# A change to a kernel

A Trainium2 kernel in raw Bass. Each change is traced through the code before it is run; then its result is given, and at the end why.

## The kernel

This version passes the check below. Parts that the changes do not touch are left out, as marked.

~~~python
import concourse.bass as bass
from concourse import mybir
from contextlib import ExitStack
P = 128
G = 16
GE = G * P
SLOTS = 3
RING = 6
QUAD = 4
QUADS = G // QUAD
NT = 125
BANK = 512
BIG = 1e30
C_IN = 128
HID = 64
ROW1 = HID + 2
HEADS = 8
HD = C_IN // HEADS
# ... lines 19 to 38 left out
    where, at = {}, 0
# ... lines 40 to 43 left out
def build(nc, t, out):
    fp32, i32 = mybir.dt.float32, mybir.dt.int32
    ALU, ACT, AX = mybir.AluOpType, mybir.ActivationFunctionType, mybir.AxisListType
    DVE_ONLY, SP_ONLY = (mybir.EngineType.DVE,), (mybir.EngineType.SP,)
    ds = bass.ds
    N = t["x"].shape[0]
    E = t["src"].shape[0]
    NCH, NG = chunk_counts(E)
    EP = NCH * P
    NW = N + P
    assert NG >= 2 * SLOTS
    _, CONST = constants()
# ... lines 56 to 77 left out
    def sbuf(ctx, name, shape, dt=fp32):
        return ctx.enter_context(nc.sbuf_tensor(f"{name}_{ctx.number}", list(shape), dt))
    def psum(ctx, name, shape):
        return ctx.enter_context(nc.psum_tensor(f"{name}_{ctx.number}", list(shape), fp32))
    def sem(ctx, name):
        ctx.semaphores.append(nc.alloc_semaphore(f"{name}_{ctx.number}"))
        return ctx.semaphores[-1]
    def wait(eng, semaphore, value):
        if not isinstance(value, int) or value > 0:
            eng.wait_ge(semaphore, value)
# ... lines 88 to 92 left out
    def spread(ap, *dims):
        return bass.AP(ap.tensor, ap.offset, [list(ap.ap[0]), *[list(d) for d in dims]])
    def over_partitions(ap, n):
        return bass.AP(ap.tensor, ap.offset, [[0, n], *[list(d) for d in ap.ap]])
    def groups_loop(eng, body):
        for g in range(NG):
            body(g, g % SLOTS)
# ... lines 100 to 124 left out
    def uses(g, slot):
        return g // SLOTS if isinstance(g, int) else (g - slot) // SLOTS
# ... lines 127 to 144 left out
    acc = sbuf(whole, "acc", [P, 2, NW])
    src_idx = sbuf(whole, "src_idx", [P, NCH], i32)
    def const(name, rows=P, cols=None):
        at, n = CONST[name]
        return consts[0:rows, at:at + (cols or n)]
    ident, iota, ones = const("ident"), const("iota"), const("ones")
# ... lines 151 to 211 left out
    def prepare_and_first():
# ... lines 213 to 216 left out
        UNITS = [(group, part) for group in range(len(GROUPS)) for part in range(3)]
# ... lines 218 to 221 left out
        with Phase() as ctx:
# ... lines 223 to 264 left out
            with nc.Block() as block:
                @block.sync
                def _(sp):
# ... lines 268 to 305 left out
                    def store_structure(n):
                        a, b = GROUPS[n].start, GROUPS[n].stop
                        chunks = lambda ap: ap[a * P:b * P].rearrange("(t c) -> c t", c=P)
# ... lines 309 to 313 left out
                    def store_unit(u):
                        n, part = UNITS[u]
# ... lines 316 to 341 left out
                def _(dve):
# ... lines 343 to 358 left out
                    def scale(i):
# ... lines 360 to 367 left out
                    done = [0]
# ... lines 369 to 391 left out
                    def unit_out(u):
                        n, part = UNITS[u]
# ... lines 394 to 436 left out
                def _(pe):
# ... lines 438 to 455 left out
                    def turn_unit(u):
                        n, part = UNITS[u]
# ... lines 458 to 469 left out
    def nodes_second():
        TURNS = N // TURN
        with Phase() as ctx:
# ... lines 473 to 476 left out
            bias = sbuf(ctx, "bias", [NT, HID])
# ... lines 478 to 486 left out
            weights_in, bias_in, w_turned, w_T_copied, to_scores_made, weights_ready, ones_set = (
                sem(ctx, n) for n in ("weights_in", "bias_in", "w_turned", "w_T_copied", "to_scores_made", "weights_ready", "ones_set"))
            stored = [sem(ctx, f"stored{m}") for m in range(3)]
            turned, den_ready, rden_ready, divided, h_ready, parts_ready, scores_ready, src_ready, dst_turned, dst_copied = (
                sem(ctx, n) for n in ("turned", "den_ready", "rden_ready", "divided", "h_ready", "parts_ready", "scores_ready",
                                      "src_ready", "dst_turned", "dst_copied"))
# ... lines 493 to 496 left out
                def _(sp):
                    sp.dma_start(w[:], t["L0_gnn_W2"]).then_inc(weights_in, 16)
                    sp.dma_start(a[:, 0:1], t["L0_gnn_a_src2"].rearrange("(k a) -> k a", a=1)).then_inc(weights_in, 16)
                    sp.dma_start(a[:, 1:2], t["L0_gnn_a_dst2"].rearrange("(k a) -> k a", a=1)).then_inc(weights_in, 16)
                    sp.dma_start(bias[:], over_partitions(t["L0_gnn_b1"], NT)).then_inc(bias_in, 16)
                    sp.wait_ge(ones_set, 1)
                    for n in range(TURNS):
                        sp.wait_ge(src_ready, n + 1)
                        move_rows(sp, turn_rows(table1, n), rows[n % 3], stored[n % 3])
                    for m in range(3):
                        sp.wait_ge(stored[m], ROWS_MOVED * len(range(m, TURNS, 3)))
# ... lines 508 to 597 left out
    class Rows:
# ... lines 599 to 624 left out
        def act_scale(self, act, n, to, rows, kind=ACT.Identity):
            act.wait_ge(self.shift_ready, n + 1)
            for s in range(WIDE):
                last = nc.scalar.activation(to[:, s, :], rows[:, s, :], kind,
                                            bias=self.shift[n % 2][:, s:s + 1], scale=self.rstd[n % 2][:, s:s + 1])
            return last
    def nodes_third():
        TURNS = N // TURN
        QKV = 3 * C_IN
        with Phase() as ctx:
            w_gat = sbuf(ctx, "w_gat", [ROW1, C_IN + 1])
            bias = sbuf(ctx, "bias", [NT, C_IN])
# ... lines 637 to 655 left out
            weights_in, gat_in, gat_set, gat_ready, weights_ready = (
# ... lines 657 to 704 left out
                def _(pool):
                    over_tiles = lambda row: spread(row, [0, WIDE], [1, C_IN])
                    def shift_x(n):
                        pool.wait_ge(x_in[n % 3], ROWS_MOVED * (n // 3 + 1))
                        nc.gpsimd.tensor_tensor(x[n % 3][:], x[n % 3][:], over_tiles(bias[:]), ALU.add).then_inc(x_shifted, 1)
                    def add_bias(n):
                        pool.wait_ge(q_copied, n + 1)
                        nc.gpsimd.tensor_tensor(q[n % 2][:], q[n % 2][:], over_tiles(b_qkv[:, 0:C_IN]), ALU.add).then_inc(q_ready, 1)
                    pool.wait_ge(gat_in, 32)
                    shift_x(0)
                    shift_x(1)
                    pool.wait_ge(weights_ready, 1)
                    for n in range(TURNS):
                        if n + 2 < TURNS:
                            shift_x(n + 2)
                        add_bias(n)
# ... lines 721 to 819 left out
    class Softmax:
        def __init__(self, ctx, heads, begun):
            self.heads, self.rows, self.begun = heads, heads * G, begun
            H, R = self.heads, self.rows
# ... lines 824 to 829 left out
            self.last = sbuf(ctx, "last", [R, G])
            self.over_chunks = [sbuf(ctx, f"over_chunks{n}", [H, G + 1]) for n in range(SLOTS)]
            self.before = sbuf(ctx, "before", [R, 1])
            self.before_all = sbuf(ctx, "before_all", [R, G])
            self.expo = sbuf(ctx, "expo", [R, P + 1])
            self.exps = sbuf(ctx, "exps", [R, P + 1])
# ... lines 836 to 842 stand in the diff
            else:
                self.pick_chunk, self.pick_head = const("chunk_of_row"), const("head_of_row")
                self.pick_row, self.pick_feature = const("row_of_head", H), const("feature_of_row")
            names = ("score_ready", "turned_ready", "last_ready", "by_head", "running", "by_row",
                     "shifted", "exps_ready", "scales_ready", "by_edge", "weights_ready")
            (self.score_ready, self.turned_ready, self.last_ready, self.by_head, self.running,
             self.by_row, self.shifted, self.exps_ready, self.scales_ready, self.by_edge,
             self.weights_ready) = (sem(ctx, n) for n in names)
# ... lines 851 to 888 left out
        def dve_exponents(self, chain):
            chain.settle()
            nc.vector.tensor_tensor(self.expo[:, 0:P], self.turned[:], self.shift[:], ALU.subtract)
            nc.vector.tensor_scalar(self.expo[:, P:P + 1], self.before[:], self.shift[:, 0:1], 0.0, ALU.subtract, ALU.min).then_inc(self.shifted, 1)
        def dve_shift(self, dve, chain, g, slot):
            self.dve_before(dve, chain, g)
            self.dve_pick_before(chain)
# ... lines 896 to 904 stand in the diff
            nc.tensor.transpose(self.turned[:], self.score[:], ident).then_inc(self.turned_ready, 1)
        def pe_by_head(self, pe, g):
            pe.wait_ge(self.begun, 1)
            pe.wait_ge(self.last_ready, g + 1)
            nc.tensor.matmul(self.small[0:self.heads, 0:G], self.pick_head, self.last[:], start=True, stop=True).then_inc(self.by_head, 1)
        def pe_by_row(self, pe, g, slot):
            pe.wait_ge(self.begun, 1)
            pe.wait_ge(self.running, g + 1)
            nc.tensor.matmul(self.small[0:self.rows, G:2 * G], self.pick_row, self.over_chunks[slot][:, 0:G], start=True, stop=True).then_inc(self.by_row, 1)
        def pe_by_edge(self, pe, g):
# ... lines 915 to 929 stand in the diff
    fills = [0] * RING
    class Gathers:
# ... lines 932 to 950 left out
        _, values = nc.values_load_multi_w_load_instructions(
            base[0:1, ds(c, n)], engines=engines, min_val=0, max_val=N,
            skip_runtime_bounds_check_because="a dst, or N for padding")
        return values
    def edges_gat(first):
        with Phase() as ctx:
            begun = sem(ctx, "begun")
            sm = Softmax(ctx, 1, begun)
            gathers = Gathers([sbuf(ctx, f"rows{n}", [P, G, ROW1]) for n in range(SLOTS)])
            local = sbuf(ctx, "local", [P, NCH])
            copies = sbuf(ctx, "copies", [P, NCH])
            base = sbuf(ctx, "base", [1, NCH], i32)
            weight = [sbuf(ctx, f"weight{n}", [P, G]) for n in range(SLOTS)]
            dst_score = [sbuf(ctx, f"dst_score{n}", [P, G]) for n in range(SLOTS)]
            picked = sbuf(ctx, "picked", [P, 2, P])
            raw_score = sbuf(ctx, "raw_score", [P, G])
            minus = [sbuf(ctx, f"minus{n}", [P, G]) for n in range(SLOTS)]
            hot = [sbuf(ctx, f"hot{j}", [P, QUAD, P]) for j in range(QUADS)]
# ... lines 969 to 975 stand in the diff
            with nc.Block() as block:
                @block.sync
                def _(sp):
                    sp.dma_start(local[:], dst_local).then_inc(fixed_in, 16)
                    sp.dma_start(copies[:], last_local).then_inc(fixed_in, 16)
                    sp.dma_start(base[:], win_base.rearrange("(a c) -> a c", a=1)).then_inc(fixed_in, 16)
                    if first:
                        sp.wait_ge(begun, 1)
                        sp.dma_start(weight_row[0:E], t["edge_weight"]).then_inc(copied, 16)
                        sp.dma_start(weight_row[E:EP].rearrange("(a n) -> a n", a=1), pad_weight[:]).then_inc(copied, 16)
                    def body(g, slot):
                        sm.load(sp, g, slot)
                        if first:
                            ap = chunk_starts(g)
                            by_head = bass.AP(ap.tensor, ap.offset, [list(ap.ap[0]), [0, HEADS], list(ap.ap[1])])
                            sp.dma_start(seg_start[ds(g * G, G), :, :], by_head).then_inc(copied, 16)
                    groups_loop(sp, body)
                    if first:
                        sp.wait_ge(copied, 16 * (2 + NG))
                @block.gpsimd
                def _(pool):
                    gathers.run(pool, summed, QUADS, table1)
                @block.vector
                def _(dve):
# ... lines 1000 to 1015 stand in the diff
                        for q in range(0, G, 4):
                            at = load_bases(base, c0 + q, 4, DVE_ONLY)
                            for k in range(q, q + 4):
                                done[0] += 1
                                pick(c0 + k, k, slot, at[k - q]).then_inc(first, 1)
                                dve.wait_ge(first, done[0])
                    def add(g, slot, k, at):
                        if k % QUAD == 0:
                            dve.wait_ge(summed, g * QUADS + (k // QUAD + 1))
                        wait(dve, added, g * G + k)
                        win = acc[0:ROW1, 0, ds(at, P)]
                        nc.vector.scalar_tensor_tensor(win, win, sm.rescale[slot][0:ROW1, k:k + 1], window[0:ROW1, k // QUAD, k % QUAD, :],
                                                       ALU.mult, ALU.add).then_inc(added, 1)
                    def body(g, slot, scores=True, sums=True):
                        behind = (slot + 1) % SLOTS
                        if scores:
                            chain.turn(g)
                        for k in range(G):
# ... lines 1034 to 1037 left out
                            if scores and sums and not (isinstance(g, int) and g == NG - 1):
                                if k % 4 == 0:
                                    ahead = load_bases(base, g * G + (k + G), 4, DVE_ONLY)
# ... lines 1041 to 1043 left out
                            if scores and k in AFTER:
                                what = AFTER[k]
                                if what == "score":
# ... lines 1047 to 1049 left out
                                    nc.vector.scalar_tensor_tensor(sm.score[:], raw_score[:], SLOPE, raw_score[:], ALU.mult, ALU.max).then_inc(sm.score_ready, 1)
                                elif what == "last":
                                    sm.dve_last(dve, chain, g, slot)
                                elif what == "running":
# ... lines 1054 to 1062 stand in the diff
                                    nc.vector.scalar_tensor_tensor(minus[slot][:], sm.edge_weights(), -1.0, twice, ALU.mult, ALU.mult)
                                    nc.vector.tensor_copy(sm.rescale[slot][:], sm.chunk_scales()).then_inc(sm.weights_ready, 1)
                    pick_first(0, 0)
                    pick_first(G, 1)
                    groups_loop(dve, lambda g, slot: body(g, slot, sums=not (isinstance(g, int) and g == 0)))
                    body(NG, NG % SLOTS, scores=False)
                    at = load_bases(base, NG * G - QUAD, QUAD, DVE_ONLY)
                    for n in range(QUAD):
# ... lines 1071 to 1077 stand in the diff
                            last = nc.scalar.activation(hot[j][:, n, :], iota, ACT.Abs, bias=local[:, ds(g * G + (j * QUAD + n), 1)], scale=-1.0)
                        last.then_inc(distance, 1)
                        act.wait_ge(distance, g * QUADS + (j + 1))
                        if j == 0:
                            act.wait_ge(sm.weights_ready, g + 1)
                        for n in range(QUAD):
                            k = j * QUAD + n
                            last = nc.scalar.activation(hot[j][:, n, :], hot[j][:, n, :], ACT.Relu,
                                                        bias=weight[slot][:, k:k + 1], scale=minus[slot][:, k:k + 1])
                        last.then_inc(hot_ready, 1)
                    def body(g, slot, scores=True, sums=True):
                        for j in range(QUADS):
                            if sums:
                                one_hot(g - 1, (slot - 1) % SLOTS, j)
                            if scores and j == 2:
                                sm.act_exp(act, g)
# ... lines 1094 to 1096 left out
                def _(pe):
                    pe.wait_ge(begun, 1)
                    def body(g, slot, scores=True, sums=True):
                        for k in range(G):
# ... lines 1101 to 1108 left out
                            if scores and k in AFTER:
                                what = AFTER[k]
# ... lines 1111 to 1120 left out
    def edges_transformer():
        PAIR = 2
        PAIRS = G // PAIR
        with Phase() as ctx:
            begun = sem(ctx, "begun")
            sm = Softmax(ctx, HEADS, begun)
# ... lines 1127 to 1133 stand in the diff
            q_win = [sbuf(ctx, f"q_win{n}", [P, QUAD, C_IN]) for n in range(2)]
            hot_T = [sbuf(ctx, f"hot_T{n}", [P, QUAD, P]) for n in range(2)]
            hot_T_ps = psum(ctx, "hot_T_ps", [P, QUAD, P])
            q_edge = psum(ctx, "q_edge", [P, QUAD, C_IN])
            window = psum(ctx, "window", [P, QUAD, PAIR, 2 * P])
            local_in = [sem(ctx, f"local_in{n}") for n in range(SLOTS)]
            q_win_in = [sem(ctx, f"q_win_in{n}") for n in range(2)]
            steps, distance, hot_ready, hot_T_turned, hot_T_ready, q_expanded, multiplied = (
# ... lines 1142 to 1148 stand in the diff
            with nc.Block() as block:
                @block.sync
                def _(sp):
                    def load_base(g):
                        wait(sp, added, (g - BASES + 1) * G)
# ... lines 1154 to 1157 left out
                    def load_group(g, slot):
                        wait(sp, hot_ready, (g - SLOTS + 1) * QUADS)
                        sp.wait_ge(begun, 1)
# ... lines 1161 to 1168 left out
                    def body(g, slot):
                        load_group(g, slot)
                        if g + 2 < NG:
                            load_base(g + 2)
                        if not isinstance(g, int) or g >= 1:
                            load_q(g - 1, 1)
                            load_q(g - 1, 2)
                            load_q(g - 1, 3)
                        load_q(g, 0)
# ... lines 1178 to 1181 left out
                def _(pool):
                    gathers.run(pool, summed, PAIRS, kv_rows)
                @block.vector
                def _(dve):
# ... lines 1186 to 1194 left out
                    def score(g, slot, j):
                        k_rows = gathers.of(g)[:, j * QUAD:(j + 1) * QUAD, 0:C_IN]
                        dve.wait_ge(multiplied, g * QUADS + (j + 1))
                        out_ = sm.score[:, j * QUAD * HEADS:(j + 1) * QUAD * HEADS]
# ... lines 1199 to 1203 left out
                    def add(g, slot, j, n, at):
                        k = j * QUAD + n
                        if k % PAIR == 0:
                            dve.wait_ge(summed, g * PAIRS + (k // PAIR + 1))
                        wait(dve, added, g * G + k)
                        win = acc[:, :, ds(at[n], P)]
                        nc.vector.scalar_tensor_tensor(
                            win, win, sm.rescale[slot][:, k:k + 1],
                            window[:, k // PAIR % QUAD, k % PAIR, :].rearrange("f (a n) -> f a n", a=2),
# ... lines 1213 to 1220 stand in the diff
                            chain.turn(g)
                        for j in range(QUADS):
                            ahead, adding = quad(g, slot, j + 2), quad(g - 1, before, j - 1)
                            chained = there(g) and j == QUADS - 1
                            if there(ahead[0]):
# ... lines 1226 to 1239 left out
                                add(*adding, 1, at)
                            if chained:
                                sm.dve_exponents(chain)
# ... lines 1243 to 1257 stand in the diff
                                sm.dve_last(dve, chain, g, slot)
                            elif there(g) and j == 2:
                                sm.dve_before(dve, chain, g)
# ... lines 1261 to 1267 left out
                def _(act):
                    def one_hot(g, slot, j):
                        wait(act, summed, (g - SLOTS) * PAIRS + (j + 1) * (QUAD // PAIR))
                        if j == 0:
                            act.wait_ge(local_in[slot], (uses(g, slot) + 1) * 16)
                        quad = slice(j * QUAD, (j + 1) * QUAD)
                        for k in range(j * QUAD, (j + 1) * QUAD):
                            last = nc.scalar.activation(hot[slot][:, k, :], iota, ACT.Abs, bias=local[slot][:, k:k + 1], scale=-1.0)
                        last.then_inc(distance, 1)
                        act.wait_ge(distance, g * QUADS + (j + 1))
                        nc.scalar.activation(hot[slot][:, quad, :], hot[slot][:, quad, :], ACT.Relu, bias=1.0, scale=-1.0).then_inc(hot_ready, 1)
                    def copy_hot_T(g, j):
# ... lines 1280 to 1293 stand in the diff
                    one_hot(0, 0, 3)
                    def body(g, slot):
                        behind = (slot + 1) % SLOTS
                        for j in range(QUADS):
# ... lines 1298 to 1315 stand in the diff
                    def turn_hot(g, slot, j):
                        wait(pe, hot_T_ready, g * QUADS + j)
                        pe.wait_ge(hot_ready, g * QUADS + (j + 1))
                        for k in range(QUAD):
                            last = nc.tensor.transpose(hot_T_ps[:, k, :], hot[slot][:, j * QUAD + k, :], ident)
# ... lines 1321 to 1327 left out
                        last.then_inc(q_expanded, 1)
                    def sum_window(g, slot, j, n):
                        k = j * QUAD + n
# ... lines 1331 to 1337 stand in the diff
                        if k % PAIR == PAIR - 1:
                            last.then_inc(summed, 1)
                    for j in range(3):
                        turn_hot(0, 0, j)
                        expand_q(0, j)
                    def body(g, slot):
                        for j in range(QUADS):
# ... lines 1345 to 1351 stand in the diff
                            if there(behind[0]):
                                sum_window(*behind, 2)
                                sum_window(*behind, 3)
                            if there(g) and j == 1:
                                sm.pe_turn(pe, g)
                            if there(ahead[0]):
                                expand_q(ahead[0], ahead[2])
                            if there(now[0]):
                                sum_window(*now, 0)
                                sum_window(*now, 1)
# ... lines 1362 to 1367 stand in the diff
                    body(NG + 1, (NG + 1) % SLOTS)
    def nodes_fourth():
# ... lines 1370 to 1651 left out
                            times_w_src(k - 3)
                        if there(k - 1):
                            turn_sum2(k - 1)
# ... lines 1655 to 1662 stand in the diff
            gathers = Gathers([sbuf(ctx, f"rows{n}", [P, G, C_IN]) for n in range(SLOTS)])
            last_at = [sbuf(ctx, f"last_at{n}", [P, G]) for n in range(SLOTS)]
            start = [sbuf(ctx, f"start{n}", [P, GE]) for n in range(SLOTS)]
# ... lines 1666 to 1670 left out
            hot = [sbuf(ctx, f"hot{j}", [P, QUAD, P]) for j in range(QUADS)]
            COLUMNS = 3
            message = [psum(ctx, f"message{n}", [C_IN, QUAD * P]) for n in range(COLUMNS)]
            turned = [psum(ctx, f"turned{n}", [P, QUAD, C_IN]) for n in range(2)]
# ... lines 1675 to 1682 stand in the diff
                    step(*(((at - back) // QUADS, (at - back) // QUADS % SLOTS, (at - back) % QUADS) if 0 <= at - back < NG * QUADS else None
                           for back in range(BACK + 1)))
            with nc.Block() as block:
                @block.sync
                def _(sp):
                    sp.dma_start(base[:], win_base.rearrange("(a c) -> a c", a=1)).then_inc(fixed_in, 16)
                    sp.dma_start(w_edge[:], t["L2_gnn_Wm"][2 * C_IN:2 * C_IN + 1, :]).then_inc(fixed_in, 16)
                    def body(g, slot):
                        load_edges(sp, g, slot, last_at, last_local, local_in, hot_ready)
                        wait(sp, scanned, (g - SLOTS + 1) * QUADS)
                        edges = ds(g * GE, GE)
                        sp.dma_start(start[slot][:], over_partitions(start_row[edges], P)).then_inc(start_in[slot], 16)
                        sp.dma_start(edge_w[slot][:], over_partitions(weight_row[edges], 1)).then_inc(start_in[slot], 16)
                    groups_loop(sp, body)
                @block.gpsimd
                def _(pool):
                    gathers.run(pool, messages, QUADS, zs_rows)
                @block.vector
                def _(dve):
                    nc.vector.memset(run_max[QUADS - 1][:, QUAD * P - 1:QUAD * P], -BIG).then_inc(begun, 1)
                    nc.vector.memset(acc[:, 0, :], 0.0).then_inc(begun, 1)
                    dve.wait_ge(begun, 2)
                    dve.wait_ge(fixed_in, 32)
                    def step(now, one_back, two_back, three_back, four_back, five_back):
                        if now:
                            g, slot, j = now
                            if j == 0:
                                dve.wait_ge(start_in[slot], (uses(g, slot) + 1) * 32)
                            dve.wait_ge(messages, g * QUADS + (j + 1))
                            wait(dve, turned_ready, (g - 1) * QUADS + (j + 1))
                            wait(dve, scanned, g * QUADS + j)
# ... lines 1714 to 1725 stand in the diff
                            dve.wait_ge(summed, g * QUADS + (j + 1))
                            for k in range(QUAD):
                                wait(dve, added, g * G + (j * QUAD + k))
                                win = acc[:, 0, ds(at[k], P)]
                                nc.vector.tensor_tensor(win, win, window[:, (g * QUADS + j) % COLUMNS, k, :], ALU.add).then_inc(added, 1)
                    steps(dve, step)
# ... lines 1732 to 1737 stand in the diff
                            wait(act, summed, g * QUADS + (j - 1))
                            nc.scalar.activation(max_rows[j % 2][:], turned[j % 2][:], ACT.Copy).then_inc(max_ready, 1)
                    steps(act, step)
                @block.tensor
                def _(pe):
                    pe.wait_ge(begun, 1)
                    pe.wait_ge(fixed_in, 32)
                    def step(now, one_back, two_back, three_back, four_back, five_back):
                        if now:
                            g, slot, j = now
                            if j == 0:
                                pe.wait_ge(start_in[slot], (uses(g, slot) + 1) * 32)
# ... lines 1750 to 1773 left out
    def nodes_fifth():
        TURNS = N // TURN
        with Phase() as ctx:
# ... lines 1777 to 1796 left out
            with nc.Block() as block:
# ... lines 1798 to 1834 left out
                def _(pool):
                    pool.wait_ge(bias_in, 48)
                    for n in range(TURNS):
                        pool.wait_ge(x_in[n % 3], ROWS_MOVED * (n // 3 + 1))
                        nc.gpsimd.tensor_tensor(x[n % 3][:], x[n % 3][:], spread(b_2[:], [0, WIDE], [1, C_IN]), ALU.add).then_inc(x_shifted, 1)
# ... lines 1840 to 1867 left out
                def _(act):
                    act.wait_ge(eps_set, 1)
                    act.wait_ge(bias_in, 48)
                    def relu_hidden(n):
                        act.wait_ge(hidden_turned, n + 1)
                        wait(act, updated, n - 1)
                        nc.scalar.activation(hidden[n % 2][:], hidden_ps[n % 2][:, 0:TURN], ACT.Relu, bias=b_1[:]).then_inc(hidden_ready, 1)
                    def scale(n):
                        wait(act, h_stored[n % 2], ROWS_MOVED * (n // 2))
                        norm.act_scale(act, n, h[n % 2], xn[n % 3], ACT.Relu).then_inc(h_ready, 1)
                    for k in range(TURNS + 3):
                        if there(k - 3):
                            scale(k - 3)
                        if there(k - 2):
                            norm.root(act, k - 2)
                        if there(k):
                            relu_hidden(k)
# ... lines 1885 to 1911 left out
    def edges_mean():
        with Phase() as ctx:
            begun = sem(ctx, "begun")
            gathers = Gathers([sbuf(ctx, f"rows{n}", [P, G, C_IN]) for n in range(SLOTS)])
            local = [sbuf(ctx, f"local{n}", [P, G]) for n in range(SLOTS)]
            base = sbuf(ctx, "base", [1, NCH], i32)
            hot = [sbuf(ctx, f"hot{j}", [P, QUAD, P]) for j in range(QUADS)]
            window = psum(ctx, "window", [C_IN, QUADS, QUAD, P])
# ... lines 1920 to 1931 stand in the diff
                @block.vector
                def _(dve):
                    nc.vector.memset(acc[:, 0, :], 0.0).then_inc(begun, 1)
# ... lines 1935 to 1945 stand in the diff
                        for n in range(QUAD):
                            k = j * QUAD + n
                            win = acc[:, 0, ds(at[n], P)]
                            wait(dve, added, 2 * (g * G + k) - 1)
                            nc.vector.tensor_tensor(win, win, window[:, j, n, :], ALU.add).then_inc(added, 1)
                            win = acc[0:1, 1, ds(at[n], P)]
                            wait(dve, added, 2 * (g * G + k))
                            nc.vector.tensor_tensor(win, win, count[:, j, n, :], ALU.add).then_inc(added, 1)
# ... lines 1954 to 1966 stand in the diff
                    adds(NG - 1, (NG - 1) % SLOTS, QUADS - 2)
                    adds(NG - 1, (NG - 1) % SLOTS, QUADS - 1)
                @block.tensor
                def _(pe):
                    pe.wait_ge(begun, 1)
                    def body(g, slot):
                        for j in range(QUADS):
                            gathers.landed(pe, g, j)
                            pe.wait_ge(hot_ready, g * QUADS + (j + 1))
                            wait(pe, added, 2 * ((g - 1) * G + (j + 1) * QUAD))
                            for n in range(QUAD):
                                nc.tensor.matmul(window[:, j, n, :], gathers.of(g)[:, j * QUAD + n, :], hot[j][:, n, :], start=True, stop=True)
                            nc.tensor.matmul(count[:, j, :, :], ones[:, 0:1], hot[j][:], start=True, stop=True).then_inc(summed, 1)
                    groups_loop(pe, body)
    def nodes_last():
        TURNS = N // TURN
        with Phase() as ctx:
# ... lines 1984 to 1989 left out
            turned, count_ready, rcount_ready, out_ready = (sem(ctx, n) for n in ("turned", "count_ready", "rcount_ready", "out_ready"))
# ... lines 1991 to 1993 left out
                def _(sp):
                    def load_x(n):
                        move_rows(sp, x[n % 4], turn_rows(x3, n), x_in[n % 4])
                    for n in range(4):
                        load_x(n)
                    for n in range(TURNS):
                        sp.wait_ge(out_ready, n + 1)
                        move_rows(sp, turn_rows(out, n), xn[n % 4], stored[n % 4])
                        if n + 4 < TURNS:
                            load_x(n + 4)
                    for m in range(4):
                        sp.wait_ge(stored[m], ROWS_MOVED * len(range(m, TURNS, 4)))
# ... lines 2006 to 2027 left out
                def _(pe):
                    for n in range(TURNS):
                        wait(pe, out_ready, n - 2)
                        for s in range(WIDE):
                            nc.tensor.transpose(sums_ps[n % 3][0:NT, s, :], of_tile(acc[:, 0, cols(n)], s), ident)
                        for s in range(WIDE):
                            last = nc.tensor.matmul(count_ps[n % 3][0:NT, s:s + 1], of_tile(acc[0:1, 1, cols(n)], s), ones[0:1, 0:1], start=True, stop=True)
                        last.then_inc(turned, 1)
# ... lines 2036 to 2061 left out
~~~

## The check

Each version is built for the chip and then run in the instruction-level simulator with its race detector on. The run must end, and the outputs must be finite and agree with the reference within bounds. A version can fail by a data race, a semaphore race, a deadlock, NaN or inf, wrong values, a read of memory that it has not written, or a refusal by the build. The simulator fills memory that was never written with NaN and refuses most reads of bytes that still belong to an earlier tile.

## Change 1, to the kernel above

~~~diff
--- before.py
+++ after.py
@@ -836,7 +836,8 @@
             self.scales = sbuf(ctx, "scales", [R, G])
             self.rescale = [sbuf(ctx, f"rescale{n}", [P, G]) for n in range(SLOTS)]
             self.turned = psum(ctx, "turned", [R, P])
-            self.small = psum(ctx, "small", [P, 3 * G + R])
+            self.small = psum(ctx, "small", [P, 3 * G])
+            self.by_edge_ps = psum(ctx, "by_edge_ps", [P, BANK])
             if heads == 1:
                 self.pick_chunk, self.pick_head = const("ident", R, G), const("ones", R, 1)
                 self.pick_row, self.pick_feature = const("ones", 1, R), const("ones", R, P)
@@ -896,9 +897,6 @@
             self.dve_maxima(chain, slot)
             self.dve_shifts(chain, slot)
             self.dve_exponents(chain)
-        def dve_scales(self, dve, g):
-            dve.wait_ge(self.exps_ready, g + 1)
-            nc.vector.tensor_scalar(self.scales[:], self.pick_chunk, self.exps[:, P:P + 1], None, ALU.mult).then_inc(self.scales_ready, 1)
         def pe_turn(self, pe, g):
             pe.wait_ge(self.begun, 1)
             pe.wait_ge(self.score_ready, g + 1)
@@ -915,15 +913,17 @@
             R = self.rows
             pe.wait_ge(self.begun, 1)
             pe.wait_ge(self.exps_ready, g + 1)
-            nc.tensor.transpose(self.small[:, 3 * G:3 * G + R], self.exps[:, 0:P], ident[0:R, 0:R])
+            nc.tensor.transpose(self.edge_weights(), self.exps[:, 0:P], ident[0:R, 0:R])
             pe.wait_ge(self.begun, 1)
             pe.wait_ge(self.scales_ready, g + 1)
             nc.tensor.matmul(self.small[:, 2 * G:3 * G], self.pick_feature, self.scales[:], start=True, stop=True).then_inc(self.by_edge, 1)
         def act_exp(self, act, g):
             act.wait_ge(self.shifted, g + 1)
             nc.scalar.activation(self.exps[:], self.expo[:], ACT.Exp).then_inc(self.exps_ready, 1)
+            act.wait_ge(self.exps_ready, g + 1)
+            nc.scalar.activation(self.scales[:], self.pick_chunk, ACT.Identity, scale=self.exps[:, P:P + 1]).then_inc(self.scales_ready, 1)
         def edge_weights(self):
-            return self.small[:, 3 * G:3 * G + self.rows]
+            return self.by_edge_ps[:, 0:self.rows]
         def chunk_scales(self):
             return self.small[:, 2 * G:3 * G]
     rows_in = [[nc.alloc_semaphore(f"rows_in{n}_{j}") for j in range(QUADS)] for n in range(RING)]
@@ -969,7 +969,11 @@
             pad_weight = sbuf(ctx, "pad_weight", [1, EP - E])
             copied = sem(ctx, "copied")
             window = psum(ctx, "window", [P, QUADS, QUAD, P])
+            iota_ps = psum(ctx, "iota_ps", [P, BANK])[:, 0:P]
+            half = sbuf(ctx, "half", [P, 1])
+            half_set = sem(ctx, "half_set")
             fixed_in = sem(ctx, "fixed_in")
+            copies_ready = sem(ctx, "copies_ready")
             first, steps = sem(ctx, "first"), sem(ctx, "steps")
             distance, hot_ready, summed, added = (sem(ctx, n) for n in ("distance", "hot_ready", "summed", "added"))
             AFTER = {1: "score", 3: "last", 5: "running", 7: "shift", 11: "scales", 14: "weights"}
@@ -1000,16 +1004,16 @@
                     chain = Chain(dve, steps)
                     if first:
                         nc.vector.memset(pad_weight[:], 0.0)
+                    nc.vector.memset(half[:], 0.5).then_inc(half_set, 1)
                     sm.dve_begin().then_inc(begun, 1)
                     nc.vector.memset(acc[:, 1, N:NW], 0.0)
                     nc.vector.memset(acc[:, 0, :], 0.0)
                     dve.wait_ge(begun, 1)
                     dve.wait_ge(fixed_in, 48)
-                    nc.vector.tensor_scalar(copies[:], copies[:], 0.0, 1.0, ALU.is_ge, ALU.add).then_inc(begun, 1)
-                    dve.wait_ge(begun, 2)
+                    dve.wait_ge(copies_ready, 2)
                     def pick(c, k, slot, at):
                         return nc.vector.scalar_tensor_tensor(
-                            picked[:, k % 2, :], iota, local[:, ds(c, 1)], acc[:, 1, ds(at, P)],
+                            picked[:, k % 2, :], iota_ps, local[:, ds(c, 1)], acc[:, 1, ds(at, P)],
                             ALU.is_equal, ALU.mult, accum_out=dst_score[slot][:, k:k + 1])
                     done = [0]
                     def pick_first(c0, slot):
@@ -1054,9 +1058,7 @@
                                     sm.dve_running(dve, chain, g, slot)
                                 elif what == "shift":
                                     sm.dve_shift(dve, chain, g, slot)
-                                elif what == "scales":
-                                    sm.dve_scales(dve, g)
-                                else:
+                                elif what == "weights":
                                     dve.wait_ge(sm.by_edge, g + 1)
                                     twice = copies[:, ds(g * G, G)]
                                     nc.vector.tensor_tensor(weight[slot][:], sm.edge_weights(), twice, ALU.mult)
@@ -1071,7 +1073,12 @@
                         add(NG - 1, (NG - 1) % SLOTS, G - QUAD + n, at[n])
                 @block.scalar
                 def _(act):
+                    nc.scalar.activation(iota_ps, iota, ACT.Copy)
+                    act.wait_ge(half_set, 1)
                     act.wait_ge(fixed_in, 48)
+                    nc.scalar.activation(copies[:], copies[:], ACT.Sign, bias=half[:]).then_inc(copies_ready, 1)
+                    act.wait_ge(copies_ready, 1)
+                    nc.scalar.activation(copies[:], copies[:], ACT.Copy, bias=1.5, scale=0.5).then_inc(copies_ready, 1)
                     def one_hot(g, slot, j):
                         wait(act, summed, (g - 1) * QUADS + (j + 1))
                         for n in range(QUAD):
@@ -1127,7 +1134,8 @@
             gathers = Gathers([sbuf(ctx, f"rows{n}", [P, G, 2 * C_IN]) for n in range(SLOTS)])
             hot = [sbuf(ctx, f"hot{n}", [P, G, P]) for n in range(SLOTS)]
             local = [sbuf(ctx, f"local{n}", [P, G]) for n in range(SLOTS)]
-            weight = sbuf(ctx, "weight", [P, G, HD, HEADS])
+            WEIGHTS = 6
+            weight = sbuf(ctx, "weight", [P, WEIGHTS * QUAD, HD, HEADS])
             BASES = 6
             base = sbuf(ctx, "base", [1, BASES * G], i32)
             base_in = [sem(ctx, f"base_in{n}") for n in range(BASES)]
@@ -1142,7 +1150,6 @@
                 sem(ctx, n) for n in ("steps", "distance", "hot_ready", "hot_T_turned", "hot_T_ready",
                                       "q_expanded", "multiplied"))
             v_weighted, summed, added = (sem(ctx, n) for n in ("v_weighted", "summed", "added"))
-            last_weights = sem(ctx, "last_weights")
             there = lambda g: not isinstance(g, int) or 0 <= g < NG
             def quad(g, slot, j):
                 return g + j // QUADS, (slot + j // QUADS) % SLOTS, j % QUADS
@@ -1213,8 +1220,8 @@
                             ALU.mult, ALU.add).then_inc(added, 1)
                     def weigh(g, slot, j):
                         v_rows = gathers.of(g)[:, j * QUAD:(j + 1) * QUAD, C_IN:2 * C_IN].rearrange("e c (d h) -> e c d h", h=HEADS)
-                        w = weight[:, j * QUAD:(j + 1) * QUAD, :, :]
-                        nc.vector.tensor_tensor(v_rows, v_rows, w, ALU.mult).then_inc(v_weighted, 1)
+                        w = sm.edge_weights()[:, j * QUAD * HEADS:(j + 1) * QUAD * HEADS]
+                        nc.vector.tensor_tensor(v_rows, v_rows, spread(w, [HEADS, QUAD], [0, HD], [1, HEADS]), ALU.mult).then_inc(v_weighted, 1)
                     def body(g, slot):
                         before = (slot - 1) % SLOTS
                         if there(g):
@@ -1243,15 +1250,11 @@
                             if there(g - 1):
                                 if j == 0:
                                     dve.wait_ge(sm.weights_ready, g)
-                                elif j == QUADS - 1:
-                                    dve.wait_ge(last_weights, g)
                                 weigh(g - 1, before, j)
                             if there(adding[0]):
                                 add(*adding, 2, at)
                             if there(g) and j == 2:
                                 sm.dve_running(dve, chain, g, slot)
-                            elif chained:
-                                sm.dve_scales(dve, g)
                             if there(adding[0]):
                                 add(*adding, 3, at)
                             if there(g) and j == 1:
@@ -1280,14 +1283,15 @@
                         act.wait_ge(hot_T_turned, g * QUADS + (j + 1))
                         wait(act, q_expanded, g * QUADS + (j - 1))
                         nc.scalar.activation(hot_T[j % 2][:], hot_T_ps[:], ACT.Copy).then_inc(hot_T_ready, 1)
-                    def copy_weights(g, slot, part):
-                        chunks = slice(0, G - QUAD) if part == 0 else slice(G - QUAD, G)
-                        n = chunks.stop - chunks.start
-                        w = sm.edge_weights()[:, chunks.start * HEADS:chunks.stop * HEADS]
-                        return nc.scalar.activation(weight[:, chunks, :, :], spread(w, [HEADS, n], [0, HD], [1, HEADS]), ACT.Copy)
-                    def last_quad_weights(g, slot):
-                        wait(act, summed, g * PAIRS)
-                        copy_weights(g, slot, 1).then_inc(last_weights, 1)
+                    def copy_weights(g):
+                        w = sm.edge_weights()
+                        at, done = g * QUADS % WEIGHTS, 0
+                        while done < QUADS:
+                            n = min(QUADS - done, WEIGHTS - at)
+                            last = nc.scalar.activation(weight[:, at * QUAD:(at + n) * QUAD, :, :], spread(w[:, done * QUAD * HEADS:(done + n) * QUAD * HEADS],
+                                                                                                          [HEADS, n * QUAD], [0, HD], [1, HEADS]), ACT.Copy)
+                            at, done = (at + n) % WEIGHTS, done + n
+                        return last
                     for j in range(3):
                         one_hot(0, 0, j)
                         copy_hot_T(0, j)
@@ -1298,18 +1302,15 @@
                             ahead = quad(g, slot, j + 3)
                             if there(ahead[0]):
                                 copy_hot_T(ahead[0], ahead[2])
-                            if j == 0 and there(g - 1):
-                                last_quad_weights(g - 1, (slot - 1) % SLOTS)
                             if j == QUADS - 1:
                                 sm.act_exp(act, g)
                             if there(g + 1):
                                 one_hot(g + 1, behind, j)
                         act.wait_ge(sm.by_edge, g + 1)
-                        wait(act, summed, g * PAIRS - QUAD // PAIR)
+                        wait(act, summed, (g - 1) * PAIRS + (2 * QUADS - WEIGHTS) * (QUAD // PAIR))
                         nc.scalar.activation(sm.rescale[slot][:], sm.chunk_scales(), ACT.Copy)
-                        copy_weights(g, slot, 0).then_inc(sm.weights_ready, 1)
+                        copy_weights(g).then_inc(sm.weights_ready, 1)
                     groups_loop(act, body)
-                    last_quad_weights(NG - 1, (NG - 1) % SLOTS)
                 @block.tensor
                 def _(pe):
                     pe.wait_ge(begun, 1)
@@ -1331,7 +1332,7 @@
                         pe.wait_ge(v_weighted, g * QUADS + (k // QUAD + 1))
                         if k % PAIR == 0:
                             wait(pe, added, g * G + (k - QUAD * PAIR + PAIR))
-                        w = weight[:, k, :, :].rearrange("e d h -> e (d h)")
+                        w = weight[:, (g * G + k) % (WEIGHTS * QUAD), :, :].rearrange("e d h -> e (d h)")
                         to = window[:, k // PAIR % QUAD, k % PAIR, :]
                         nc.tensor.matmul(to[:, 0:P], gathers.of(g)[:, k, C_IN:2 * C_IN], hot[slot][:, k, :], start=True, stop=True)
                         last = nc.tensor.matmul(to[:, P:2 * P], w, hot[slot][:, k, :], start=True, stop=True)
@@ -1345,7 +1346,7 @@
                             ahead = quad(g, slot, j + 3)
                             behind, now = quad(g - 1, (slot - 1) % SLOTS, j - 1), quad(g - 1, (slot - 1) % SLOTS, j)
                             if there(g) and j == 2:
-                                wait(pe, last_weights, g)
+                                wait(pe, sm.weights_ready, g)
                                 sm.pe_by_head(pe, g)
                             if there(ahead[0]):
                                 turn_hot(*ahead)
@@ -1362,6 +1363,7 @@
                             if there(g) and j == 2:
                                 sm.pe_by_row(pe, g, slot)
                             elif there(g) and j == 3:
+                                wait(pe, v_weighted, g * QUADS)
                                 sm.pe_by_edge(pe, g)
                     groups_loop(pe, body)
                     body(NG, NG % SLOTS)
@@ -1655,8 +1657,12 @@
     def load_edges(sp, g, slot, local, local_from, local_in, one_hots):
         wait(sp, one_hots, (g - SLOTS + 1) * QUADS)
         sp.dma_start(local[slot][:], local_from[:, ds(g * G, G)]).then_inc(local_in[slot], 16)
-    def one_hots(out_, at):
-        return nc.vector.tensor_tensor(out_, spread(iota, [0, QUAD], [1, P]), spread(at, [1, QUAD], [0, P]), ALU.is_equal)
+    def one_hots(act, out_, at, distance, quads):
+        for n in range(QUAD):
+            last = nc.scalar.activation(out_[:, n, :], iota, ACT.Abs, bias=at[:, n:n + 1], scale=-1.0)
+        last.then_inc(distance, 1)
+        act.wait_ge(distance, quads)
+        return nc.scalar.activation(out_[:], out_[:], ACT.Relu, bias=1.0, scale=-1.0)
     def edges_max():
         with Phase() as ctx:
             begun = sem(ctx, "begun")
@@ -1675,8 +1681,8 @@
             window = psum(ctx, "window", [C_IN, COLUMNS, QUAD, P])
             fixed_in = sem(ctx, "fixed_in")
             local_in, start_in = ([sem(ctx, f"{n}{m}") for m in range(SLOTS)] for n in ("local_in", "start_in"))
-            messages, scanned, turned_ready, max_ready, hot_ready, summed, added = (
-                sem(ctx, n) for n in ("messages", "scanned", "turned_ready", "max_ready", "hot_ready", "summed", "added"))
+            messages, scanned, turned_ready, max_ready, distance, hot_ready, summed, added = (
+                sem(ctx, n) for n in ("messages", "scanned", "turned_ready", "max_ready", "distance", "hot_ready", "summed", "added"))
             BACK = 5
             def steps(eng, step):
                 for at in range(NG * QUADS + BACK):
@@ -1714,12 +1720,6 @@
                             nc.vector.tensor_tensor_scan(
                                 run_max[j][:], start[slot][:, j * QUAD * P:(j + 1) * QUAD * P], message[(g * QUADS + j) % COLUMNS][:],
                                 run_max[(j - 1) % QUADS][:, QUAD * P - 1:QUAD * P], ALU.add, ALU.max).then_inc(scanned, 1)
-                        if three_back:
-                            g, slot, j = three_back
-                            if j == 0:
-                                dve.wait_ge(local_in[slot], (uses(g, slot) + 1) * 16)
-                            wait(dve, summed, (g - 1) * QUADS + (j + 1))
-                            one_hots(hot[j][:], last_at[slot][:, j * QUAD:(j + 1) * QUAD]).then_inc(hot_ready, 1)
                         if five_back:
                             g, slot, j = five_back
                             at = load_bases(base, g * G + j * QUAD, QUAD, DVE_ONLY)
@@ -1732,6 +1732,12 @@
                 @block.scalar
                 def _(act):
                     def step(now, one_back, two_back, three_back, four_back, five_back):
+                        if two_back:
+                            g, slot, j = two_back
+                            if j == 0:
+                                act.wait_ge(local_in[slot], (uses(g, slot) + 1) * 16)
+                            wait(act, summed, (g - 1) * QUADS + (j + 1))
+                            one_hots(act, hot[j], last_at[slot][:, j * QUAD:(j + 1) * QUAD], distance, g * QUADS + (j + 1)).then_inc(hot_ready, 1)
                         if three_back:
                             g, slot, j = three_back
                             act.wait_ge(turned_ready, g * QUADS + (j + 1))
@@ -1920,12 +1926,20 @@
             count = psum(ctx, "count", [1, QUADS, QUAD, P])
             fixed_in = sem(ctx, "fixed_in")
             local_in = [sem(ctx, f"local_in{m}") for m in range(SLOTS)]
-            hot_ready, summed, added = (sem(ctx, n) for n in ("hot_ready", "summed", "added"))
+            distance, hot_ready, summed, added = (sem(ctx, n) for n in ("distance", "hot_ready", "summed", "added"))
             with nc.Block() as block:
                 @block.sync
                 def _(sp):
                     sp.dma_start(base[:], win_base.rearrange("(a c) -> a c", a=1)).then_inc(fixed_in, 16)
                     groups_loop(sp, lambda g, slot: load_edges(sp, g, slot, local, dst_local, local_in, hot_ready))
+                @block.scalar
+                def _(act):
+                    def body(g, slot):
+                        act.wait_ge(local_in[slot], (uses(g, slot) + 1) * 16)
+                        for j in range(QUADS):
+                            wait(act, summed, (g - 1) * QUADS + (j + 1))
+                            one_hots(act, hot[j], local[slot][:, j * QUAD:(j + 1) * QUAD], distance, g * QUADS + (j + 1)).then_inc(hot_ready, 1)
+                    groups_loop(act, body)
                 @block.gpsimd
                 def _(pool):
                     gathers.run(pool, summed, QUADS, h3_rows)
@@ -1935,11 +1949,6 @@
                     nc.vector.memset(acc[0:1, 1, :], 0.0).then_inc(begun, 1)
                     dve.wait_ge(begun, 2)
                     dve.wait_ge(fixed_in, 16)
-                    def hots(g, slot, j):
-                        if j == 0:
-                            dve.wait_ge(local_in[slot], (uses(g, slot) + 1) * 16)
-                        wait(dve, summed, (g - 1) * QUADS + (j + 1))
-                        one_hots(hot[j][:], local[slot][:, j * QUAD:(j + 1) * QUAD]).then_inc(hot_ready, 1)
                     def adds(g, slot, j):
                         at = load_bases(base, g * G + j * QUAD, QUAD, DVE_ONLY)
                         dve.wait_ge(summed, g * QUADS + (j + 1))
@@ -1954,13 +1963,9 @@
                     def quad(g, slot, j):
                         return g + j // QUADS, (slot + j // QUADS) % SLOTS, j % QUADS
                     there = lambda g: not isinstance(g, int) or 0 <= g < NG
-                    for j in range(2):
-                        hots(0, 0, j)
                     def body(g, slot):
                         for j in range(QUADS):
-                            ahead, behind = quad(g, slot, j + 2), quad(g, slot, j - 2)
-                            if there(ahead[0]):
-                                hots(*ahead)
+                            behind = quad(g, slot, j - 2)
                             if there(behind[0]):
                                 adds(*behind)
                     groups_loop(dve, body)
~~~

### Trace

1. Hunks, in order.
- Softmax: `small` shrinks to [P, 48]. New `by_edge_ps` [P, 512] holds the edge-weight transpose. `dve_scales` goes, and `act_exp` now writes `scales`.
- edges_gat: `iota_ps`, `half`, `half_set`, `copies_ready`. `copies` is computed on ACT, `pick` reads `iota_ps`, and `begun` reaches only 1.
- edges_transformer: `weight` becomes a ring of 6 quads and `last_weights` goes. `weigh` reads PSUM, and PE gains waits on `weights_ready` and `v_weighted`.
- edges_max and edges_mean: one-hots move to ACT with a `distance` semaphore.

2. PSUM space. edges_gat holds `window` at 16·128·4 = 8192 B = 4 banks, `by_edge_ps` 1, `iota_ps` 1, and `turned` plus `small` 1 or 2, so at most 8. The transformer holds `window` 4, `hot_T_ps` 1, `q_edge` 1, `by_edge_ps` 1, and `turned` (512 B) plus `small` (192 B). If those two share a bank the total is 8; if each is padded to a bank it is 9. The printed `psum` helper does not settle the padding. The spelling `psum(ctx, "iota_ps", [P, BANK])[:, 0:P]` asks for a whole bank and uses a quarter, which would be pointless if small tensors were padded. Sharing is the likelier reading, and a residual risk stays.

3. SBUF. `weight` grows from 16·128·4 = 8192 B to 24·128·4 = 12288 B. N and E are not printed, so no total can be formed.

4. Softmax scales on ACT. `act_exp(g)` writes `exps`, waits `exps_ready` g+1, then reads `exps[:, P:P + 1]` as scale, so the same-engine read is ordered. The input `pick_chunk` is [R, G] and so is `scales`. Could `scales` be overwritten while PE reads the former one? In the transformer, ACT ended body g-1 with `act.wait_ge(sm.by_edge, g)`. In gat, `one_hot(g-1, ..., 0)` waits `weights_ready` g, which follows DVE's wait on `by_edge` g. Both precede `act_exp(g)`.

5. The removed DVE wait on `exps_ready` also kept `expo` from being rewritten during the exp. For gat, DVE still waits `by_edge` g+1 at k=14, before the exponents of g+1. For the transformer, `dve.wait_ge(sm.weights_ready, g)` at j=0 of body g implies the exp of g-1, and `dve_exponents` comes at j=3.

6. gat, `copies`. Old value: 2 for x ≥ 0, else 1. New: Sign(x+0.5) is +1 for 0 and above, -1 for -1; times 0.5 plus 1.5 gives 2 or 1. `half` is covered by `half_set` 1, the load by `fixed_in` 48, and the second ACT op by `copies_ready` 1. DVE waits for 2, so `twice` reads finished data.

7. gat, `iota_ps`. ACT writes it first, without an increment. ScalarE is strict FIFO by the Trainium skill's PSUM page, and the increment to 2 comes from an ACT op issued after a wait on the preceding one. DVE waits for that 2 before `pick`, so the bank is written. `pick` has one PSUM tensor (`iota_ps`) and one SBUF tensor (`acc`), which is legal. No printed engine writes that bank afterwards.

8. gat, lost order. Formerly the `tensor_scalar` after the two `acc` memsets raised `begun` to 2, and DVE waited on it. Now `begun` 1 comes from `dve_begin`, before them, and `copies_ready` comes from ACT. Does the first `pick` read memset bytes? It reads `acc[:, 1, ds(at, P)]` for chunk 0; the unordered memsets cover `acc[:, 1, N:NW]` and plane 0. Overlap needs at + 128 > N. The note "a dst, or N for padding" puts N on padding chunks, and `weight_row[E:EP]` places padding last. So chunk 0 has a real dst base, expected low in dst order, and reads other columns. After that pick, `dve.wait_ge(first, done[0])` orders everything earlier on the FIFO queue. Plane 0 is first touched by `add` later still. A detector using the real address sees no overlap; one taking the whole range 0..N would object.

9. gat, `by_edge_ps` reuse. PE transposes g after `exps_ready` g+1, which follows `one_hot(g-1)` waiting `weights_ready` g. DVE's last read for g-1 is before that increment.

10. Transformer ring. Group starts are g·4 mod 6 = 0, 4, 2, 0. For g=1, the loop writes quads 4,5 then 0,1; PE reads `(16+k) % 24` = 16..23, 0..7, which agrees. Overwriting needs the first 4g-2 quads summed, which is 8g-4. The code waits (g-1)·8 + 2·2 = 8g-4. At g=1 that is 4, at g=0 it is skipped, and at the last g it is 8(NG-1)-4, reachable from PE's own body NG-1.

11. Transformer, `weigh`. The slice [P, 32] spread as [8,4],[0,16],[1,8] matches c, d, h. One input is PSUM, the other SBUF. Does PE overwrite it? `wait(pe, v_weighted, g * QUADS)` stands before `pe_by_edge(g)`, and that is exactly all weighs of g-1. The same count was already met by `sum_window(g-1, 3, 0)`, so no new cycle arises. ACT's `copy_weights(g)` follows `by_edge` g+1, thus after DVE's reads of g-1; DVE's reads of g follow `weights_ready` g+1. The two readers of that bank never meet.

12. `small` after the change. `by_head(g)` follows `weights_ready` g, after ACT's rescale copy of g-1. If `turned` shares that bank, `pe_turn(g)` needs scores of g. The quad-3 score falls at DVE j=1, after the j=0 wait on `weights_ready` g, so ACT's read is over.

13. edges_max. ACT at two_back writes `hot[j]` after `summed` (g-1)·4+j+1, the former user of that buffer. At step s it needs quad s-6, which PE, at most five steps back, can deliver. `distance` counts 1, 2, 3 in quad order. `load_edges` waits `hot_ready` (g-2)·4, and that increment now follows ACT's Abs reads of `last_at`. The scan keeps its own waits on `turned_ready` and `scanned`. Abs then Relu(1-d) yields 1 at equality and 0 for -1.

14. edges_mean. ACT waits `local_in`, then `summed` (g-1)·4+j+1; PE waits `hot_ready` g·4+j+1 and `added`. DVE runs two quads behind and the two trailing `adds` finish. For g=0 nothing in ACT depends on DVE, so no cycle forms.

15. Weighing. No certain fault follows from the printed lines. The riskiest access is the first gat `pick` beside the unordered memset of `acc[:, 1, N:NW]`; differing columns, then the `first` wait, close it. Next is the transformer's bank count, which fits if `turned` and `small` share a bank. The forecast is a pass.

Verdict before the run: it passes the check (chance of passing: 71 in 100).

### Result

The version was refused by the build.

~~~text
AssertionError: ran out of PSUM while allocating tensor window_7 (dt.float32[128, 4, 2, 256])
  line 2064, in kernel: build(nc, t, out)
  line 2043, in build: phase()
  line 1146, in edges_transformer: window = psum(ctx, "window", [P, QUAD, PAIR, 2 * P])
  line 81, in psum: return ctx.enter_context(nc.psum_tensor(f"{name}_{ctx.number}", list(shape), fp32))
~~~

## Trying a fix

PSUM runs out at `window_7`, dt.float32[128, 4, 2, 256], in `edges_transformer`. That tensor takes 4·2·256·4 = 8192 B, four of eight banks. `hot_T_ps`, `q_edge` and the new `by_edge_ps` are 2048 B each, one bank apiece. `turned` (512 B) and `small` (192 B) would fit beside them in one shared bank, so the refusal shows that they take one each: 3 + 2 + 4 = 9. Step 2 named this total and preferred 8. The added `by_edge_ps` set it off. A repair must free one bank while `by_edge_ps` stays apart, because DVE's `weigh` reads it while PE runs `pe_turn` and `pe_by_head`. Placing `turned` and `small` in one tensor does that. `edges_gat` held exactly eight banks and was not refused.

~~~diff
--- before.py
+++ after.py
@@ -836,6 +836,7 @@
             self.scales = sbuf(ctx, "scales", [R, G])
             self.rescale = [sbuf(ctx, f"rescale{n}", [P, G]) for n in range(SLOTS)]
-            self.turned = psum(ctx, "turned", [R, P])
-            self.small = psum(ctx, "small", [P, 3 * G])
+            chain_ps = psum(ctx, "chain_ps", [P, BANK])
+            self.turned = chain_ps[0:R, 0:P]
+            self.small = chain_ps[:, P:P + 3 * G]
             self.by_edge_ps = psum(ctx, "by_edge_ps", [P, BANK])
             if heads == 1:
~~~

The transformer now takes 1 + 1 + 1 + 1 + 4 = 8 banks, and `edges_gat` takes 7. The columns 0:128 and 128:176 are disjoint, and nothing accumulates there. The new risk is a bank collision, but `pe_turn` waits for scores made after the last reads of `small`, and PE's writes to `small` alternate with DVE's reads of `turned` through `last_ready`, `by_row` and `exps_ready`. The unordered `acc` memset before the first `pick` remains a smaller risk. Chance of passing: 85 in 100.

The patched version passed the check.

The run confirms that one bank was missing: with `turned` and `small` in `chain_ps`, every phase builds and the check passes; the patched version was not run on a chip. The patch cures the fault, adds no wait and keeps every part of the change. The forecast's alternation through `last_ready` and `by_row` rests on the left-out bodies of `dve_last`, `dve_running` and `dve_before`, so that detail is likely, not shown.

## Why change 1 failed

The rule comes from the message together with the code: tensors allocated separately here do not share a bank, and the Trainium skill's PSUM page gives 8 banks of 2 KiB per partition. Plain byte packing would have come to 15040 B of 16384 B and fitted. Before the change the edge weights lay inside `small` (704 B), so the transformer phase took 1+1+1+1+4 = 8 banks.

On a chip. The build refuses this version, so no program exists and nothing reaches a chip.

The trace in hindsight. Step 2 went wrong. It found both totals, 8 shared and 9 padded, then chose "Sharing is the likelier reading" on the ground that `[:, 0:P]` of a `[P, BANK]` tensor would be pointless under padding. A full-bank declaration is harmless under padding, so it proves nothing either way.

Its clause "at most 8" for `edges_gat` shows that this phase fits under either reading, so it could not decide. The printed removal should have raised the risk, though it does not settle the padding: the former `small` carried the edge weights at offset `3 * G`, and counted with padding the former transformer phase filled exactly 8 banks. Under that count a further full-bank tensor goes one bank over, yet the finding was carried only as "a residual risk" into a pass.

Step 8's suspicion of the memset of `acc[:, 1, N:NW]` is not a second fault that the check reports: the patched version keeps those lines and passes. Step 12 had already traced part of the order that a bank shared by `turned` and `small` needs: in the transformer phase, `pe_turn` comes after ACT's last read of `small`. It did not trace PE's writes to `small` against DVE's reads of `turned`. The patched version relies on both orders without a new wait. The counts in step 10 hold on recounting.

To carry over. When a change splits a PSUM tensor or adds one, count whole banks in every phase, giving each separately allocated tensor whole banks of its own unless the code itself places two in one allocation. If a phase then needs more than 8, expect the build to refuse it.
